# A change to a kernel

A Trainium2 kernel in Tile for eight cores. Each change is traced through the code before it is run; then its result is given, and at the end why.

## The inputs

From the reference program:

~~~python
kernel_name = 'mk_seq_preln_d1_jaxref_r8_8a84ef'
~~~

The reference program's inputs, by name, type and shape, before any split over the cores:

~~~text
L0_attn_x: bfloat16 [8, 512, 128]
L0_attn_W_qkv: bfloat16 [384, 128]
L0_attn_b_qkv: bfloat16 [384]
L0_attn_W_proj: bfloat16 [128, 128]
L0_attn_b_proj: bfloat16 [128]
L0_ffn_Wg: bfloat16 [128, 8]
L0_ffn_alpha: bfloat16 [8]
L0_ffn_ln_w: bfloat16 [8, 128]
L0_ffn_ln_b: bfloat16 [8, 128]
L0_ffn_fc1_w: bfloat16 [8, 128, 512]
L0_ffn_fc1_b: bfloat16 [8, 512]
L0_ffn_fc2_w: bfloat16 [8, 512, 128]
L0_ffn_fc2_b: bfloat16 [8, 128]
~~~

## The kernel

This version passes the check below.

~~~python
from concourse import mybir, bass
F32 = mybir.dt.float32
BF = mybir.dt.bfloat16
ALU = mybir.AluOpType
ACTF = mybir.ActivationFunctionType
ENG = mybir.EngineType
EPS = 1e-5
def input_shard_spec():
    return {"L0_attn_x": (("core_a", "core_b", "hbm"), None, None)}
def kernel(tc, ins, outs):
    nc = tc.nc
    out = outs[0]
    x_d = ins["L0_attn_x"]
    with (
        tc.sbuf_pool(name="const", bufs=1) as cp,
        tc.sbuf_pool(name="work", bufs=2) as wp,
        tc.sbuf_pool(name="pp", bufs=8) as ppool,
        tc.psum_pool(name="ps", bufs=2) as ps,
        tc.manual_schedule(engines={ENG.PE, ENG.Activation, ENG.DVE, ENG.Pool, ENG.SP}),
    ):
        x_sb = cp.tile([128, 4, 128], BF, name="x_sb")
        xv = x_d[0, :, :].rearrange("(i p) c -> p i c", p=128)
        wq_nat = cp.tile([128, 3, 128], BF, name="wq_nat")
        bqk = cp.tile([128, 3], BF, name="bqk")
        wp_nat = cp.tile([128, 128], BF, name="wp_nat")
        bv_b = cp.tile([128, 128], BF, name="bv_b")
        bp_b = cp.tile([128, 128], BF, name="bp_b")
        al_b = cp.tile([128, 8], BF, name="al_b")
        lnw = cp.tile([128, 8], BF, name="lnw")
        lnb = cp.tile([128, 8], BF, name="lnb")
        wg_sb = cp.tile([128, 8], BF, name="wg_sb")
        fc1n = cp.tile([128, 8, 512], BF, name="fc1n")
        fcb = [cp.tile([128, 512], BF, name=f"fcb{z}") for z in range(3)]
        fc2w = cp.tile([128, 8, 4, 128], BF, name="fc2w")
        fc2b = cp.tile([8, 128], BF, name="fc2b")
        dum = cp.tile([128, 512], BF, name="dum")
        nc.vector.memset(dum[:], 0.0)
        def load_fcb(e):
            nc.sync.dma_start(out=fcb[e % 3][127:128, :], in_=ins["L0_ffn_fc1_b"][e : e + 1, :])
        for z in range(3):
            nc.vector.memset(fcb[z][:], 0.0)
        with nc.allow_non_contiguous_dma(reason="small vectors"):
            nc.sync.dma_start(out=x_sb[:, 0:1, :], in_=xv[:, 0:1, :])
            nc.scalar.dma_start(out=x_sb[:, 1:2, :], in_=xv[:, 1:2, :])
            nc.scalar.dma_start(
                out=wq_nat[:],
                in_=ins["L0_attn_W_qkv"][:, :].rearrange("(a p) c -> p a c", p=128),
            )
            nc.sync.dma_start(out=x_sb[:, 2:4, :], in_=xv[:, 2:4, :])
            nc.scalar.dma_start(
                out=bqk[:], in_=ins["L0_attn_b_qkv"][:].rearrange("(a p) -> p a", p=128)
            )
            nc.sync.dma_start(
                out=bv_b[:],
                in_=ins["L0_attn_b_qkv"][256:384].unsqueeze(0).broadcast_to([128, 128]),
            )
            nc.sync.dma_start(out=lnw[:], in_=ins["L0_ffn_ln_w"][:, :].rearrange("e c -> c e"))
            nc.sync.dma_start(out=lnb[:], in_=ins["L0_ffn_ln_b"][:, :].rearrange("e c -> c e"))
            nc.sync.dma_start(out=wp_nat[:], in_=ins["L0_attn_W_proj"][:, :])
            nc.sync.dma_start(
                out=bp_b[:], in_=ins["L0_attn_b_proj"][:].unsqueeze(0).broadcast_to([128, 128])
            )
            nc.sync.dma_start(out=wg_sb[:], in_=ins["L0_ffn_Wg"][:, :])
            for z in range(3):
                load_fcb(z)
            for h in range(2):
                nc.sync.dma_start(
                    out=fc1n[:, 4 * h : 4 * h + 4, :],
                    in_=ins["L0_ffn_fc1_w"][4 * h : 4 * h + 4, :, :].rearrange("e c f -> c e f"),
                )
            nc.sync.dma_start(
                out=al_b[:], in_=ins["L0_ffn_alpha"][:].unsqueeze(0).broadcast_to([128, 8])
            )
            nc.sync.dma_start(out=fc2b[:], in_=ins["L0_ffn_fc2_b"][:, :])
            for h in range(4):
                nc.sync.dma_start(
                    out=fc2w[:, 2 * h : 2 * h + 2, :, :],
                    in_=ins["L0_ffn_fc2_w"][2 * h : 2 * h + 2, :, :].rearrange(
                        "e (j p) h -> p e j h", p=128
                    ),
                )
        nc.scalar.preload_act_table(ACTF.Exp)
        ident = cp.tile([128, 128], BF, name="ident")
        nc.gpsimd.memset(ident[:], 0.0)
        nc.gpsimd.affine_select(
            out=ident[:], in_=ident[:], compare_op=ALU.not_equal, fill=1.0, base=0,
            pattern=[[-1, 128]], channel_multiplier=1,
        )
        m8c = cp.tile([128, 8, 2], BF, name="m8c")
        nc.gpsimd.memset(m8c[:], 1.0)
        nc.gpsimd.affine_select(
            out=m8c[:], in_=m8c[:], compare_op=ALU.is_ge, fill=0.0, base=0,
            pattern=[[-8, 8], [-64, 2]], channel_multiplier=1,
        )
        nc.gpsimd.affine_select(
            out=m8c[:], in_=m8c[:], compare_op=ALU.is_ge, fill=0.0, base=7,
            pattern=[[8, 8], [64, 2]], channel_multiplier=-1,
        )
        nhalf = cp.tile([128, 4], F32, name="nhalf")
        nc.gpsimd.memset(nhalf[:], -0.5)
        m8s = cp.tile([128, 8], F32, name="m8s")
        nc.vector.reduce_sum(m8s[:], m8c[:], axis=mybir.AxisListType.X)
        m8 = cp.tile([128, 8, 128], BF, name="m8")
        nc.vector.tensor_copy(m8[:], m8s[:].unsqueeze(2).broadcast_to([128, 8, 128]))
        ffn_on = []
        def misc(shape, dt, nm):
            if ffn_on and nm != "y_ps":
                return ps.tile(shape, dt, name=nm, tag="o", bufs=1)
            return ps.tile(shape, dt, name=nm, tag="m", bufs=3)
        o_t = {}
        cur = [0, False]
        def new_o(i):
            o_t[i] = ps.tile([128, 512], F32, name="o_ps", tag="o", bufs=1)
            cur[0] = i
        def warm(n, cols=368):
            for _ in range(n):
                nc.tensor.matmul(
                    o_t[cur[0]][:, 144 : 144 + cols], dum[:, 0:128], dum[:, 0:cols],
                    start=not cur[1], stop=not cur[1], skip_group_check=True,
                )
        wT = cp.tile([128, 3, 128], BF, name="wT")
        pT = cp.tile([128, 128], BF, name="pT")
        xnT = cp.tile([128, 4, 128], BF, name="xnT")
        kT = cp.tile([128, 4, 128], BF, name="kT")
        qm = cp.tile([128, 4, 8, 128], BF, name="qm")
        vx = cp.tile([128, 4, 16, 9], BF, name="vx")
        xb = cp.tile([128, 4, 128], F32, name="xb")
        st1 = cp.tile([128, 4, 6], F32, name="st1")
        mv1 = cp.tile([128, 4, 2], F32, name="mv1")
        ve1 = cp.tile([128, 4], F32, name="ve1")
        rs1 = cp.tile([128, 4], F32, name="rs1")
        xn_t, xT_t, qk_t, v_t, qT_t = {}, {}, {}, {}, {}
        def w_transposes():
            wT_ps = misc([128, 3, 128], BF, "wT_ps")
            for a in range(3):
                nc.tensor.transpose(wT_ps[:, a, :], wq_nat[:, a, :], ident[:])
            nc.scalar.copy(wT[:], wT_ps[:])
        def stats_a(i, n=1):
            for k in range(i, i + n):
                nc.vector.bn_stats(st1[:, k, :], x_sb[:, k, :])
        def stats_b(i, n=1):
            for k in range(i, i + n):
                nc.vector.bn_aggr(mv1[:, k, :], st1[:, k, :])
            nc.vector.tensor_scalar_add(ve1[:, i : i + n], mv1[:, i : i + n, 1], EPS)
            nc.gpsimd.tensor_tensor(
                out=rs1[:, i : i + n], in0=ve1[:, i : i + n], in1=nhalf[:, 0:n], op=ALU.pow
            )
        def f_xn(i):
            xn = wp.tile([128, 128], BF, name="xn")
            nc.vector.tensor_scalar(
                out=xn[:], in0=x_sb[:, i, :], scalar1=mv1[:, i, 0:1], scalar2=rs1[:, i : i + 1],
                op0=ALU.subtract, op1=ALU.mult,
            )
            xn_t[i] = xn
        def f_T(i):
            xT_ps = misc([128, 128], BF, "xT_ps")
            nc.tensor.transpose(xT_ps[:], xn_t[i][:], ident[:])
            xT_t[i] = xT_ps
        def f_Tc(i, eng=None):
            if eng is nc.scalar:
                nc.scalar.copy(xnT[:, i, :], xT_t[i][:])
            else:
                nc.vector.tensor_copy(xnT[:, i, :], xT_t[i][:])
        def f_qk(i):
            q_ps = misc([128, 128], F32, "q_ps")
            nc.tensor.matmul(q_ps[:], wT[:, 0, :], xnT[:, i, :])
            k_ps = misc([128, 128], F32, "k_ps")
            nc.tensor.matmul(k_ps[:], wT[:, 1, :], xnT[:, i, :])
            qk_t[i] = (q_ps, k_ps)
        def f_v(i):
            v_ps = misc([128, 128], F32, "v_ps")
            nc.tensor.matmul(v_ps[:], xnT[:, i, :], wT[:, 2, :])
            v_t[i] = v_ps
        def f_kc(i, eng=None):
            if eng is nc.scalar:
                nc.scalar.activation(kT[:, i, :], qk_t[i][1][:], ACTF.Identity, bias=bqk[:, 1:2])
            else:
                nc.vector.tensor_scalar(
                    out=kT[:, i, :], in0=qk_t[i][1][:], scalar1=bqk[:, 1:2], scalar2=None,
                    op0=ALU.add,
                )
        def f_qc(i):
            qT = wp.tile([128, 128], BF, name="qT")
            nc.vector.tensor_scalar(
                out=qT[:], in0=qk_t[i][0][:], scalar1=bqk[:, 0:1], scalar2=None, op0=ALU.add,
            )
            qT_t[i] = qT
        def f_qm(i, a):
            nc.vector.tensor_tensor(
                out=qm[:, i, 4 * a : 4 * a + 4, :],
                in0=qT_t[i][:].unsqueeze(1).broadcast_to([128, 4, 128]),
                in1=m8[:, 4 * a : 4 * a + 4, :], op=ALU.mult,
            )
        def f_vc(i):
            nc.vector.tensor_tensor(
                out=vx[:, i, :, 0:8], in0=v_t[i][:].rearrange("p (h d) -> p h d", h=16),
                in1=bv_b[:].rearrange("p (h d) -> p h d", h=16), op=ALU.add,
            )
        d0 = cp.tile([128, 128], BF, name="d0")
        me = cp.tile([128, 8, 128], BF, name="me")
        iota8 = cp.tile([128, 8], F32, name="iota8")
        wgp = cp.tile([128, 8], BF, name="wgp")
        w1 = cp.tile([128, 8, 512], BF, name="w1")
        def prep_pool():
            nc.gpsimd.affine_select(
                out=d0[:], in_=ident[:], compare_op=ALU.is_gt, fill=-1.0, base=127,
                pattern=[[0, 128]], channel_multiplier=-1,
            )
            nc.gpsimd.memset(d0[:, 127:128], 0.0)
            nc.gpsimd.iota(
                iota8[:], pattern=[[1, 8]], base=0, channel_multiplier=0,
                allow_small_or_imprecise_dtypes=True,
            )
        def prep_me():
            nc.gpsimd.tensor_tensor(
                out=me[:], in0=d0[:].unsqueeze(1).broadcast_to([128, 8, 128]),
                in1=lnw[:].unsqueeze(2).broadcast_to([128, 8, 128]), op=ALU.mult,
            )
            nc.gpsimd.tensor_copy(me[:, :, 127:128], lnb[:].unsqueeze(2))
        def prep_xb(i):
            nc.gpsimd.tensor_tensor(out=xb[:, i, :], in0=x_sb[:, i, :], in1=bp_b[:], op=ALU.add)
        s_small, w1_t = {}, {}
        def small_pe():
            pT_ps = misc([128, 128], BF, "pT_ps")
            nc.tensor.transpose(pT_ps[:], wp_nat[:], ident[:])
            wgp_ps = misc([128, 8], F32, "wgp_ps")
            nc.tensor.matmul(wgp_ps[:], d0[:], wg_sb[:])
            s_small[0] = (pT_ps, wgp_ps)
        def small_dve():
            pT_ps, wgp_ps = s_small[0]
            nc.vector.tensor_copy(pT[:], pT_ps[:])
            nc.vector.tensor_copy(wgp[:], wgp_ps[:])
        def prep_pe(e):
            w1_ps = misc([128, 512], F32, "w1_ps")
            nc.tensor.matmul(w1_ps[:], me[:, e, :], fc1n[:, e, :])
            w1_t[e] = w1_ps
        def prep_dve(e):
            nc.vector.tensor_tensor(
                out=w1[:, e, :], in0=w1_t[e][:], in1=fcb[e % 3][:], op=ALU.add,
            )
            if e + 3 < 8:
                load_fcb(e + 3)
        hT = cp.tile([128, 4, 128], BF, name="hT")
        acc = cp.tile([128, 4, 128], F32, name="acc")
        comb = cp.tile([128, 4, 8], F32, name="comb")
        PAIRS = []
        for i in range(4):
            PAIRS.append((i, i))
            PAIRS += [(i, j) for j in range(i)]
        NP = len(PAIRS)
        s_t, p_t = {}, {}
        pv_n = [0] * 4
        def qk(k):
            p, a = divmod(k, 2)
            i, j = PAIRS[p]
            s_ps = ps.tile([128, 2, 4, 128], F32, name="s_ps", tag="s", bufs=2)
            for g in range(2):
                nc.tensor.matmul(
                    s_ps[:, g, :, :], kT[64 * g : 64 * g + 64, j, :],
                    qm[64 * g : 64 * g + 64, i, 4 * a : 4 * a + 4, :],
                    tile_position=(64 * g, 0),
                )
            s_t[p, a] = s_ps
        def ex(k):
            p, a = divmod(k, 2)
            i, j = PAIRS[p]
            p_sb = ppool.tile([128, 8, 128], BF, name="p_sb")
            nc.scalar.activation(
                p_sb[:], s_t.pop((p, a))[:].rearrange("p a b t -> p (a b) t"), ACTF.Exp,
                scale=8 ** -0.5,
            )
            if i == j:
                nc.gpsimd.affine_select(
                    out=p_sb[:], in_=p_sb[:], compare_op=ALU.is_ge, fill=0.0, base=0,
                    pattern=[[0, 8], [1, 128]], channel_multiplier=-1,
                )
            p_t[p, a] = p_sb
        def pv(k):
            p, a = divmod(k, 2)
            i, j = PAIRS[p]
            done = pv_n[i]
            pv_n[i] += 1
            if done == 0 and i > 0:
                new_o(i)
            cur[1] = True
            p_sb = p_t.pop((p, a))
            for n in range(8):
                h = (n // 4) * 8 + a * 4 + n % 4
                nc.tensor.matmul(
                    o_t[i][:, 9 * h : 9 * h + 9], p_sb[:, n, :], vx[:, j, h, :],
                    start=(done == 0 and n == 0), stop=(done == 2 * i + 1 and n == 7),
                    skip_group_check=True,
                )
        on_t, oT_t, oTs_t, pr_t, x1_t, mv_t, ab_t, rr_t, h_t, hT_t = ({} for _ in range(10))
        lg_t, c_t, cb_t, cTp_t, cT_t, fb_t, th_t = ({} for _ in range(7))
        def norm(i):
            o_ps = o_t[i][:, 0:144].rearrange("p (h d) -> p h d", h=16)
            rden = wp.tile([128, 16], F32, name="rden")
            nc.vector.reciprocal(rden[:], o_ps[:, :, 8])
            on = wp.tile([128, 16, 8], BF, name="on")
            nc.vector.tensor_tensor(
                out=on[:], in0=o_ps[:, :, 0:8],
                in1=rden[:].unsqueeze(2).broadcast_to([128, 16, 8]), op=ALU.mult,
            )
            on_t[i] = on
        def oT_pe(i):
            oT_t[i] = misc([128, 128], BF, "oT_ps")
            nc.tensor.transpose(oT_t[i][:], on_t[i][:].rearrange("p h d -> p (h d)"), ident[:])
        def oT_dve(i):
            oTs_t[i] = wp.tile([128, 128], BF, name="oT")
            nc.vector.tensor_copy(oTs_t[i][:], oT_t[i][:])
        def pr_pe(i):
            pr_t[i] = misc([128, 128], F32, "pr_ps")
            nc.tensor.matmul(pr_t[i][:], oTs_t[i][:], pT[:])
        def x1_dve(i):
            x1 = wp.tile([128, 128], F32, name="x1", bufs=4)
            nc.vector.tensor_tensor(out=x1[:], in0=pr_t[i][:], in1=xb[:, i, :], op=ALU.add)
            st = wp.tile([128, 6], F32, name="st")
            mv = wp.tile([128, 2], F32, name="mv", bufs=4)
            nc.vector.bn_stats(st[:], x1[:])
            nc.vector.bn_aggr(mv[:], st[:])
            ab = wp.tile([128, 2], F32, name="ab", bufs=4)
            nc.vector.tensor_scalar(
                out=ab[:, 0:1], in0=mv[:, 1:2], scalar1=1.0 + EPS, scalar2=EPS * EPS,
                op0=ALU.mult, op1=ALU.add,
            )
            nc.vector.tensor_scalar_add(ab[:, 1:2], mv[:, 1:2], EPS)
            x1_t[i], mv_t[i], ab_t[i] = x1, mv, ab
        def rr_pool(i):
            rr_t[i] = wp.tile([128, 2], F32, name="rr", bufs=4)
            nc.gpsimd.tensor_tensor(out=rr_t[i][:], in0=ab_t[i][:], in1=nhalf[:, 0:2], op=ALU.pow)
        def h_dve(i):
            rr, ab = rr_t[i], ab_t[i]
            h_sb = wp.tile([128, 128], BF, name="h_sb")
            nc.vector.tensor_scalar(
                out=h_sb[:], in0=x1_t[i][:], scalar1=mv_t[i][:, 0:1], scalar2=rr[:, 0:1],
                op0=ALU.subtract, op1=ALU.mult,
            )
            rat = wp.tile([128, 1], F32, name="rat", bufs=4)
            nc.vector.scalar_tensor_tensor(
                out=rat[:], in0=rr[:, 1:2], scalar=rr[:, 0:1], in1=ab[:, 0:1],
                op0=ALU.mult, op1=ALU.mult,
            )
            nc.vector.memset(h_sb[:, 127:128], 1.0)
            h_t[i] = (h_sb, rat)
        def hT_pe(i):
            hT_t[i] = misc([128, 128], BF, "hT_ps")
            nc.tensor.transpose(hT_t[i][:], h_t[i][0][:], ident[:])
        def hT_dve(i):
            nc.vector.tensor_copy(hT[:, i, :], hT_t[i][:])
        def lg_pe(i):
            lg_t[i] = misc([128, 8], F32, "lg_ps")
            nc.tensor.matmul(lg_t[i][:], hT[:, i, :], wgp[:])
        def gate_dve(i):
            lg = wp.tile([128, 8], F32, name="lg")
            nc.vector.tensor_copy(lg[:], lg_t[i][:])
            m8v = wp.tile([128, 8], F32, name="m8v")
            nc.vector.max(m8v[:], lg[:])
            ix = wp.tile([128, 8], mybir.dt.uint32, name="ix")
            nc.vector.max_index(ix[:], m8v[:], lg[:])
            dl = wp.tile([128, 1], F32, name="dl")
            nc.vector.scalar_tensor_tensor(
                out=dl[:], in0=m8v[:, 0:1], scalar=m8v[:, 1:2], in1=h_t[i][1][:],
                op0=ALU.subtract, op1=ALU.mult,
            )
            ixf = wp.tile([128, 2], F32, name="ixf")
            nc.vector.tensor_copy(ixf[:], ix[:, 0:2])
            c_t[i] = (dl, ixf)
        def comb_a(i):
            th = wp.tile([128, 1], F32, name="th")
            nc.scalar.activation(th[:], c_t[i][0][:], ACTF.Tanh, scale=0.5)
            th_t[i] = th
        def comb_p(i):
            ixf, th = c_t[i][1], th_t[i]
            ww = wp.tile([128, 2], F32, name="ww")
            nc.gpsimd.tensor_scalar(
                out=ww[:, 0:1], in0=th[:], scalar1=0.5, scalar2=0.5, op0=ALU.mult, op1=ALU.add
            )
            nc.gpsimd.tensor_scalar(
                out=ww[:, 1:2], in0=th[:], scalar1=-0.5, scalar2=0.5, op0=ALU.mult, op1=ALU.add
            )
            c1 = wp.tile([128, 8], F32, name="c1")
            c2 = wp.tile([128, 8], F32, name="c2")
            nc.gpsimd.tensor_scalar(
                out=c1[:], in0=iota8[:], scalar1=ixf[:, 0:1], scalar2=ww[:, 0:1],
                op0=ALU.is_equal, op1=ALU.mult,
            )
            nc.gpsimd.tensor_scalar(
                out=c2[:], in0=iota8[:], scalar1=ixf[:, 1:2], scalar2=ww[:, 1:2],
                op0=ALU.is_equal, op1=ALU.mult,
            )
            nc.gpsimd.tensor_tensor(out=c1[:], in0=c1[:], in1=c2[:], op=ALU.add)
            nc.gpsimd.tensor_tensor(out=comb[:, i, :], in0=c1[:], in1=al_b[:], op=ALU.mult)
            cb = wp.tile([128, 8], BF, name="cb")
            nc.gpsimd.tensor_copy(cb[:], comb[:, i, :])
            cb_t[i] = cb
        def cT_pe(i):
            cTp_t[i] = misc([8, 128], BF, "cT_ps")
            nc.tensor.transpose(cTp_t[i][:], cb_t[i][:], ident[:])
        def cT_dve(i):
            cT_t[i] = wp.tile([8, 128], BF, name="cT")
            nc.vector.tensor_copy(cT_t[i][:], cTp_t[i][:])
        def fb_pe(i):
            fb_t[i] = misc([128, 128], F32, "fb_ps")
            nc.tensor.matmul(fb_t[i][:], cT_t[i][:], fc2b[:])
        acc_at = {}
        def fb_dve(i):
            base = acc_at.get(i, x1_t[i][:])
            nc.vector.tensor_tensor(out=acc[:, i, :], in0=fb_t[i][:], in1=base, op=ALU.add)
            acc_at[i] = acc[:, i, :]
        mine = cp.tile([128, 4, 128], BF, name="mine")
        every = cp.tile([128, 4, 8, 128], BF, name="every")
        hp_t, a_t, y_t = {}, {}, {}
        def fc1(n):
            i, ep = divmod(n, 4)
            h_ps = ps.tile([128, 2, 4, 128], F32, name="h_ps", tag="s", bufs=2)
            for e2 in range(2):
                for j in range(4):
                    nc.tensor.matmul(
                        h_ps[:, e2, j, :], w1[:, 2 * ep + e2, 128 * j : 128 * j + 128],
                        hT[:, i, :],
                    )
            hp_t[n] = h_ps
        def gelu(n):
            a_sb = wp.tile([128, 2, 4, 128], BF, name="a_sb", bufs=3)
            nc.scalar.activation(
                a_sb[:].rearrange("p a b t -> p (a b t)"),
                hp_t.pop(n)[:].rearrange("p a b t -> p (a b t)"), ACTF.Gelu_apprx_tanh,
            )
            a_t[n] = a_sb
        def fc2(n):
            i, ep = divmod(n, 4)
            a_sb = a_t.pop(n)
            for e2 in range(2):
                y_ps = misc([128, 128], F32, "y_ps")
                for j in range(4):
                    nc.tensor.matmul(
                        y_ps[:], a_sb[:, e2, j, :], fc2w[:, 2 * ep + e2, j, :],
                        start=(j == 0), stop=(j == 3),
                    )
                y_t[n, e2] = y_ps
        def ffn_acc(n):
            i, ep = divmod(n, 4)
            for e2 in range(2):
                e = 2 * ep + e2
                nc.vector.scalar_tensor_tensor(
                    out=(mine if e == 7 else acc)[:, i, :], in0=y_t.pop((n, e2))[:],
                    scalar=comb[:, i, e : e + 1], in1=acc_at.get(i, x1_t[i][:]),
                    op0=ALU.mult, op1=ALU.add,
                )
                acc_at[i] = acc[:, i, :]
        new_o(0)
        warm(8)
        w_transposes()
        stats_a(0)
        stats_b(0)
        stats_a(1)
        stats_b(1)
        nc.gpsimd.memset(vx[:, :, :, 8:9], 1.0)
        f_xn(0)
        warm(5, 128)
        f_T(0)
        f_Tc(0, nc.scalar)
        warm(3, 128)
        stats_a(2, 2)
        f_qk(0)
        f_xn(1)
        stats_b(2, 2)
        prep_pool()
        prep_me()
        f_T(1)
        f_qc(0)
        f_kc(0, nc.scalar)
        f_Tc(1, nc.scalar)
        f_qm(0, 0)
        warm(2)
        qk(0)
        f_qm(0, 1)
        f_qk(1)
        qk(1)
        f_qc(1)
        f_kc(1)
        f_qm(1, 0)
        f_qm(1, 1)
        f_v(0)
        warm(3)
        NB = lambda f, *a: (lambda: f(*a))
        PE = {
            0: [NB(f_T, 2), NB(f_v, 1), NB(warm, 2)],
            1: [NB(f_qk, 2), NB(warm, 1)],
            2: [NB(warm, 1)],
            3: [NB(f_v, 2), NB(small_pe), NB(warm, 1)],
            4: [NB(prep_pe, 0), NB(warm, 1), NB(oT_pe, 0)],
            5: [NB(prep_pe, 1), NB(f_T, 3)],
            6: [NB(f_qk, 3), NB(warm, 1)],
            7: [NB(pr_pe, 0), NB(f_v, 3), NB(warm, 1)],
            8: [NB(prep_pe, 2), NB(warm, 1), NB(oT_pe, 1)],
            9: [NB(prep_pe, 3)],
            10: [NB(pr_pe, 1), NB(warm, 1)],
            11: [NB(prep_pe, 4), NB(hT_pe, 0)],
            12: [NB(prep_pe, 5), NB(lg_pe, 0)],
            13: [NB(warm, 1)],
            14: [NB(prep_pe, 6), NB(warm, 1), NB(oT_pe, 2), NB(hT_pe, 1)],
            15: [NB(lg_pe, 1), NB(pr_pe, 2), NB(warm, 1)],
            16: [NB(prep_pe, 7)],
            17: [NB(warm, 2)],
            18: [NB(hT_pe, 2), NB(cT_pe, 0), NB(warm, 2)],
            19: [NB(lg_pe, 2), NB(fb_pe, 0), NB(warm, 2)],
        }
        DV = {
            0: [NB(f_vc, 0), NB(f_Tc, 2)],
            1: [NB(f_qc, 2), NB(f_kc, 2), NB(f_vc, 1)],
            2: [NB(f_qm, 2, 0), NB(f_qm, 2, 1)],
            3: [NB(norm, 0), NB(f_vc, 2), NB(small_dve), NB(prep_xb, 0), NB(prep_xb, 1)],
            4: [NB(prep_dve, 0), NB(oT_dve, 0)],
            5: [NB(prep_dve, 1), NB(f_Tc, 3)],
            6: [NB(f_qc, 3), NB(f_kc, 3)],
            7: [NB(norm, 1), NB(f_vc, 3), NB(f_qm, 3, 0), NB(x1_dve, 0), NB(rr_pool, 0)],
            8: [NB(oT_dve, 1), NB(f_qm, 3, 1), NB(prep_dve, 2), NB(prep_xb, 2), NB(prep_xb, 3)],
            9: [NB(prep_dve, 3)],
            10: [NB(h_dve, 0), NB(x1_dve, 1), NB(rr_pool, 1)],
            11: [NB(prep_dve, 4), NB(hT_dve, 0)],
            12: [NB(prep_dve, 5), NB(gate_dve, 0)],
            13: [NB(norm, 2), NB(h_dve, 1)],
            14: [NB(prep_dve, 6), NB(oT_dve, 2), NB(hT_dve, 1)],
            15: [NB(gate_dve, 1), NB(x1_dve, 2), NB(comb_p, 0), NB(rr_pool, 2)],
            16: [NB(prep_dve, 7)],
            17: [NB(h_dve, 2)],
            18: [NB(hT_dve, 2), NB(cT_dve, 0), NB(comb_p, 1)],
            19: [NB(gate_dve, 2), NB(fb_dve, 0)],
        }
        AC = {15: [NB(comb_a, 0)], 18: [NB(comb_a, 1)]}
        PV_AT = {5: 4, 6: 3, 9: 8, 10: 7, 15: 14, 16: 13}
        for k in range(20):
            for f in AC.get(k, []):
                f()
            ex(k)
            if k == 0:
                f_xn(2)
            if k + 2 < 20:
                qk(k + 2)
            else:
                fc1(k - 18)
            if k >= 2 and k not in (4, 8, 14):
                pv(PV_AT.get(k, k - 2))
            if k == 3:
                f_xn(3)
            for f in PE[k]:
                f()
            if k in (4, 8, 14):
                pv(k - 2)
            for f in DV[k]:
                f()
        pv(18)
        pv(19)
        norm(3)
        ffn_on.append(1)
        FPE = {
            0: [NB(cT_pe, 1)],
            1: [NB(oT_pe, 3)],
            2: [NB(pr_pe, 3)],
            3: [NB(fb_pe, 1)],
            5: [NB(hT_pe, 3)],
            6: [NB(lg_pe, 3)],
            7: [NB(cT_pe, 2)],
            8: [NB(fb_pe, 2)],
            12: [NB(cT_pe, 3)],
            13: [NB(fb_pe, 3)],
        }
        FDV = {
            0: [NB(cT_dve, 1)],
            1: [NB(oT_dve, 3)],
            2: [NB(x1_dve, 3), NB(rr_pool, 3)],
            4: [NB(fb_dve, 1), NB(h_dve, 3)],
            5: [NB(hT_dve, 3)],
            6: [NB(gate_dve, 3)],
            7: [NB(cT_dve, 2)],
            9: [NB(fb_dve, 2)],
            12: [NB(cT_dve, 3)],
            14: [NB(fb_dve, 3)],
        }
        FAC = {2: [NB(comb_a, 2), NB(comb_p, 2)], 9: [NB(comb_a, 3), NB(comb_p, 3)]}
        ov = out[:, :, :].rearrange("b (i p) c -> i p b c", p=128)
        with tc.collective(
            replica_groups=[list(range(8))], shared_outs=[every[:]], sems=4
        ) as cc:
            for n in range(16):
                for f in FAC.get(n, []):
                    f()
                gelu(n)
                if n + 2 < 16:
                    fc1(n + 2)
                fc2(n)
                for f in FPE.get(n, []):
                    f()
                ffn_acc(n)
                for f in FDV.get(n, []):
                    f()
                if n % 4 == 3:
                    i = n // 4
                    inc = cc.remote_dma_broadcast_einops(
                        every[:, i, :, :], mine[:, i, :], remote_sem=cc.sems[i],
                        repeat="R p f -> S p R f",
                    )
                    cc.wait_inc(cc.sems[i], inc, acquire=[every[:, i, :, :]])
                    nc.sync.dma_start(out=ov[i], in_=every[:, i, :, :])
~~~

## The check

Each version is built for the chip and then run in the instruction-level simulator with its race detector on. The run must end, and the outputs must be finite and agree with the reference within bounds. A version can fail by a data race, a semaphore race, a deadlock, NaN or inf, wrong values, a read of memory that it has not written, or a refusal by the build. The simulator fills memory that was never written with NaN and refuses most reads of bytes that still belong to an earlier tile. Tile gives a tile its slot at its first write; tiles of one tag take their slots in the order in which the code first writes them, while other ready work may be reordered; a deadlock over slots is found when the kernel is built. The race detector takes semaphore waits and drains, with what follows from them, as order. Queue order serves between TensorE's matmuls and transposes, except in the row-tile case below; on another engine it does not order a compute instruction's write after an earlier compute instruction's read, whatever the distance. It also counts as data races, when nothing orders them, two engines on one PSUM bank and 32-partition quadrant, reads included; two matmuls from different row tiles of one tiling mode into one bank and quadrant; and two Pool instructions in which different Q7 cores both read or both write the same 16 partitions, the cores being counted from each operand's start partition. A wait on an engine's compute instruction covers its earlier compute instructions. Most reads of SBUF or PSUM bytes last written under another tensor's name are refused, padding included.

## Change 1, to the kernel above

~~~diff
--- before.py
+++ after.py
@@ -32,7 +32,8 @@
         fc1n = cp.tile([128, 8, 512], BF, name="fc1n")
         fcb = [cp.tile([128, 512], BF, name=f"fcb{z}") for z in range(3)]
         fc2w = cp.tile([128, 8, 4, 128], BF, name="fc2w")
-        fc2b = cp.tile([8, 128], BF, name="fc2b")
+        fc2b = cp.tile([128, 128], BF, name="fc2b")
+        cbp = [cp.tile([128, 128], BF, name=f"cbp{z}") for z in range(4)]
         dum = cp.tile([128, 512], BF, name="dum")
         nc.vector.memset(dum[:], 0.0)
         def load_fcb(e):
@@ -71,7 +72,6 @@
             nc.sync.dma_start(
                 out=al_b[:], in_=ins["L0_ffn_alpha"][:].unsqueeze(0).broadcast_to([128, 8])
             )
-            nc.sync.dma_start(out=fc2b[:], in_=ins["L0_ffn_fc2_b"][:, :])
             for h in range(4):
                 nc.sync.dma_start(
                     out=fc2w[:, 2 * h : 2 * h + 2, :, :],
@@ -96,7 +96,7 @@
             out=m8c[:], in_=m8c[:], compare_op=ALU.is_ge, fill=0.0, base=7,
             pattern=[[8, 8], [64, 2]], channel_multiplier=-1,
         )
-        nhalf = cp.tile([128, 4], F32, name="nhalf")
+        nhalf = cp.tile([128, 2], F32, name="nhalf")
         nc.gpsimd.memset(nhalf[:], -0.5)
         m8s = cp.tile([128, 8], F32, name="m8s")
         nc.vector.reduce_sum(m8s[:], m8c[:], axis=mybir.AxisListType.X)
@@ -127,7 +127,6 @@
         xb = cp.tile([128, 4, 128], F32, name="xb")
         st1 = cp.tile([128, 4, 6], F32, name="st1")
         mv1 = cp.tile([128, 4, 2], F32, name="mv1")
-        ve1 = cp.tile([128, 4], F32, name="ve1")
         rs1 = cp.tile([128, 4], F32, name="rs1")
         xn_t, xT_t, qk_t, v_t, qT_t = {}, {}, {}, {}, {}
         def w_transposes():
@@ -141,9 +140,9 @@
         def stats_b(i, n=1):
             for k in range(i, i + n):
                 nc.vector.bn_aggr(mv1[:, k, :], st1[:, k, :])
-            nc.vector.tensor_scalar_add(ve1[:, i : i + n], mv1[:, i : i + n, 1], EPS)
-            nc.gpsimd.tensor_tensor(
-                out=rs1[:, i : i + n], in0=ve1[:, i : i + n], in1=nhalf[:, 0:n], op=ALU.pow
+            nc.gpsimd.tensor_scalar(
+                out=rs1[:, i : i + n], in0=mv1[:, i : i + n, 1], scalar1=EPS, scalar2=-0.5,
+                op0=ALU.add, op1=ALU.pow,
             )
         def f_xn(i):
             xn = wp.tile([128, 128], BF, name="xn")
@@ -201,7 +200,16 @@
         iota8 = cp.tile([128, 8], F32, name="iota8")
         wgp = cp.tile([128, 8], BF, name="wgp")
         w1 = cp.tile([128, 8, 512], BF, name="w1")
+        epa = cp.tile([128, 2], F32, name="epa")
+        epb = cp.tile([128, 2], F32, name="epb")
         def prep_pool():
+            nc.gpsimd.memset(fc2b[:], 0.0)
+            for z in range(4):
+                nc.gpsimd.memset(cbp[z][:], 0.0)
+            nc.gpsimd.memset(epa[:, 0:1], 1.0 + EPS)
+            nc.gpsimd.memset(epa[:, 1:2], 1.0)
+            nc.gpsimd.memset(epb[:, 0:1], EPS * EPS)
+            nc.gpsimd.memset(epb[:, 1:2], EPS)
             nc.gpsimd.affine_select(
                 out=d0[:], in_=ident[:], compare_op=ALU.is_gt, fill=-1.0, base=127,
                 pattern=[[0, 128]], channel_multiplier=-1,
@@ -211,6 +219,8 @@
                 iota8[:], pattern=[[1, 8]], base=0, channel_multiplier=0,
                 allow_small_or_imprecise_dtypes=True,
             )
+        def load_fc2b():
+            nc.sync.dma_start(out=fc2b[0:8, :], in_=ins["L0_ffn_fc2_b"][:, :])
         def prep_me():
             nc.gpsimd.tensor_tensor(
                 out=me[:], in0=d0[:].unsqueeze(1).broadcast_to([128, 8, 128]),
@@ -293,16 +303,18 @@
                 )
         on_t, oT_t, oTs_t, pr_t, x1_t, mv_t, ab_t, rr_t, h_t, hT_t = ({} for _ in range(10))
         lg_t, c_t, cb_t, cTp_t, cT_t, fb_t, th_t = ({} for _ in range(7))
-        def norm(i):
-            o_ps = o_t[i][:, 0:144].rearrange("p (h d) -> p h d", h=16)
-            rden = wp.tile([128, 16], F32, name="rden")
-            nc.vector.reciprocal(rden[:], o_ps[:, :, 8])
-            on = wp.tile([128, 16, 8], BF, name="on")
+        rd_t, st_t, dl_t, ix_t = {}, {}, {}, {}
+        def o_view(i):
+            return o_t[i][:, 0:144].rearrange("p (h d) -> p h d", h=16)
+        def rden(i):
+            rd_t[i] = wp.tile([128, 16], F32, name="rden")
+            nc.vector.reciprocal(rd_t[i][:], o_view(i)[:, :, 8])
+        def on_dve(i):
+            on_t[i] = wp.tile([128, 16, 8], BF, name="on")
             nc.vector.tensor_tensor(
-                out=on[:], in0=o_ps[:, :, 0:8],
-                in1=rden[:].unsqueeze(2).broadcast_to([128, 16, 8]), op=ALU.mult,
-            )
-            on_t[i] = on
+                out=on_t[i][:], in0=o_view(i)[:, :, 0:8],
+                in1=rd_t[i][:].unsqueeze(2).broadcast_to([128, 16, 8]), op=ALU.mult,
+            )
         def oT_pe(i):
             oT_t[i] = misc([128, 128], BF, "oT_ps")
             nc.tensor.transpose(oT_t[i][:], on_t[i][:].rearrange("p h d -> p (h d)"), ident[:])
@@ -312,66 +324,66 @@
         def pr_pe(i):
             pr_t[i] = misc([128, 128], F32, "pr_ps")
             nc.tensor.matmul(pr_t[i][:], oTs_t[i][:], pT[:])
-        def x1_dve(i):
-            x1 = wp.tile([128, 128], F32, name="x1", bufs=4)
-            nc.vector.tensor_tensor(out=x1[:], in0=pr_t[i][:], in1=xb[:, i, :], op=ALU.add)
-            st = wp.tile([128, 6], F32, name="st")
-            mv = wp.tile([128, 2], F32, name="mv", bufs=4)
-            nc.vector.bn_stats(st[:], x1[:])
-            nc.vector.bn_aggr(mv[:], st[:])
+        def x1a(i):
+            x1_t[i] = wp.tile([128, 128], F32, name="x1", bufs=4)
+            nc.vector.tensor_tensor(out=x1_t[i][:], in0=pr_t[i][:], in1=xb[:, i, :], op=ALU.add)
+        def x1b(i):
+            st_t[i] = wp.tile([128, 6], F32, name="st")
+            nc.vector.bn_stats(st_t[i][:], x1_t[i][:])
+        def x1c(i):
+            mv_t[i] = wp.tile([128, 2], F32, name="mv", bufs=4)
+            nc.vector.bn_aggr(mv_t[i][:], st_t[i][:])
+        def rr_pool(i):
             ab = wp.tile([128, 2], F32, name="ab", bufs=4)
-            nc.vector.tensor_scalar(
-                out=ab[:, 0:1], in0=mv[:, 1:2], scalar1=1.0 + EPS, scalar2=EPS * EPS,
+            nc.gpsimd.scalar_tensor_tensor(
+                out=ab[:], in0=epa[:], scalar=mv_t[i][:, 1:2], in1=epb[:],
                 op0=ALU.mult, op1=ALU.add,
             )
-            nc.vector.tensor_scalar_add(ab[:, 1:2], mv[:, 1:2], EPS)
-            x1_t[i], mv_t[i], ab_t[i] = x1, mv, ab
-        def rr_pool(i):
+            ab_t[i] = ab
             rr_t[i] = wp.tile([128, 2], F32, name="rr", bufs=4)
-            nc.gpsimd.tensor_tensor(out=rr_t[i][:], in0=ab_t[i][:], in1=nhalf[:, 0:2], op=ALU.pow)
+            nc.gpsimd.tensor_tensor(out=rr_t[i][:], in0=ab[:], in1=nhalf[:], op=ALU.pow)
         def h_dve(i):
-            rr, ab = rr_t[i], ab_t[i]
             h_sb = wp.tile([128, 128], BF, name="h_sb")
             nc.vector.tensor_scalar(
-                out=h_sb[:], in0=x1_t[i][:], scalar1=mv_t[i][:, 0:1], scalar2=rr[:, 0:1],
+                out=h_sb[:], in0=x1_t[i][:], scalar1=mv_t[i][:, 0:1], scalar2=rr_t[i][:, 0:1],
                 op0=ALU.subtract, op1=ALU.mult,
             )
-            rat = wp.tile([128, 1], F32, name="rat", bufs=4)
-            nc.vector.scalar_tensor_tensor(
-                out=rat[:], in0=rr[:, 1:2], scalar=rr[:, 0:1], in1=ab[:, 0:1],
-                op0=ALU.mult, op1=ALU.mult,
-            )
             nc.vector.memset(h_sb[:, 127:128], 1.0)
-            h_t[i] = (h_sb, rat)
+            h_t[i] = h_sb
         def hT_pe(i):
             hT_t[i] = misc([128, 128], BF, "hT_ps")
-            nc.tensor.transpose(hT_t[i][:], h_t[i][0][:], ident[:])
+            nc.tensor.transpose(hT_t[i][:], h_t[i][:], ident[:])
         def hT_dve(i):
             nc.vector.tensor_copy(hT[:, i, :], hT_t[i][:])
         def lg_pe(i):
             lg_t[i] = misc([128, 8], F32, "lg_ps")
             nc.tensor.matmul(lg_t[i][:], hT[:, i, :], wgp[:])
         def gate_dve(i):
-            lg = wp.tile([128, 8], F32, name="lg")
-            nc.vector.tensor_copy(lg[:], lg_t[i][:])
-            m8v = wp.tile([128, 8], F32, name="m8v")
-            nc.vector.max(m8v[:], lg[:])
-            ix = wp.tile([128, 8], mybir.dt.uint32, name="ix")
-            nc.vector.max_index(ix[:], m8v[:], lg[:])
-            dl = wp.tile([128, 1], F32, name="dl")
-            nc.vector.scalar_tensor_tensor(
-                out=dl[:], in0=m8v[:, 0:1], scalar=m8v[:, 1:2], in1=h_t[i][1][:],
+            m8v = wp.tile([128, 8], F32, name="m8v", bufs=4)
+            nc.vector.max(m8v[:], lg_t[i][:])
+            ix_t[i] = wp.tile([128, 8], mybir.dt.uint32, name="ix", bufs=4)
+            nc.vector.max_index(ix_t[i][:], m8v[:], lg_t[i][:])
+            c_t[i] = m8v
+        def dl_pool(i):
+            rr, m8v = rr_t[i], c_t[i]
+            rat = wp.tile([128, 1], F32, name="rat")
+            nc.gpsimd.scalar_tensor_tensor(
+                out=rat[:], in0=rr[:, 1:2], scalar=rr[:, 0:1], in1=ab_t[i][:, 0:1],
+                op0=ALU.mult, op1=ALU.mult,
+            )
+            dl_t[i] = wp.tile([128, 1], F32, name="dl", bufs=4)
+            nc.gpsimd.scalar_tensor_tensor(
+                out=dl_t[i][:], in0=m8v[:, 0:1], scalar=m8v[:, 1:2], in1=rat[:],
                 op0=ALU.subtract, op1=ALU.mult,
             )
-            ixf = wp.tile([128, 2], F32, name="ixf")
-            nc.vector.tensor_copy(ixf[:], ix[:, 0:2])
-            c_t[i] = (dl, ixf)
         def comb_a(i):
             th = wp.tile([128, 1], F32, name="th")
-            nc.scalar.activation(th[:], c_t[i][0][:], ACTF.Tanh, scale=0.5)
+            nc.scalar.activation(th[:], dl_t[i][:], ACTF.Tanh, scale=0.5)
             th_t[i] = th
         def comb_p(i):
-            ixf, th = c_t[i][1], th_t[i]
+            th = th_t[i]
+            ixf = wp.tile([128, 2], F32, name="ixf")
+            nc.gpsimd.tensor_copy(ixf[:], ix_t[i][:, 0:2])
             ww = wp.tile([128, 2], F32, name="ww")
             nc.gpsimd.tensor_scalar(
                 out=ww[:, 0:1], in0=th[:], scalar1=0.5, scalar2=0.5, op0=ALU.mult, op1=ALU.add
@@ -391,14 +403,12 @@
             )
             nc.gpsimd.tensor_tensor(out=c1[:], in0=c1[:], in1=c2[:], op=ALU.add)
             nc.gpsimd.tensor_tensor(out=comb[:, i, :], in0=c1[:], in1=al_b[:], op=ALU.mult)
-            cb = wp.tile([128, 8], BF, name="cb")
-            nc.gpsimd.tensor_copy(cb[:], comb[:, i, :])
-            cb_t[i] = cb
+            nc.gpsimd.tensor_copy(cbp[i][:, 0:8], comb[:, i, :])
         def cT_pe(i):
-            cTp_t[i] = misc([8, 128], BF, "cT_ps")
-            nc.tensor.transpose(cTp_t[i][:], cb_t[i][:], ident[:])
+            cTp_t[i] = misc([128, 128], BF, "cT_ps")
+            nc.tensor.transpose(cTp_t[i][:], cbp[i][:], ident[:])
         def cT_dve(i):
-            cT_t[i] = wp.tile([8, 128], BF, name="cT")
+            cT_t[i] = wp.tile([128, 128], BF, name="cT")
             nc.vector.tensor_copy(cT_t[i][:], cTp_t[i][:])
         def fb_pe(i):
             fb_t[i] = misc([128, 128], F32, "fb_ps")
@@ -423,10 +433,13 @@
             hp_t[n] = h_ps
         def gelu(n):
             a_sb = wp.tile([128, 2, 4, 128], BF, name="a_sb", bufs=3)
-            nc.scalar.activation(
-                a_sb[:].rearrange("p a b t -> p (a b t)"),
-                hp_t.pop(n)[:].rearrange("p a b t -> p (a b t)"), ACTF.Gelu_apprx_tanh,
-            )
+            h_ps = hp_t.pop(n)
+            for lo, hi in [(0, 1), (1, 2)] if n == 15 else [(0, 2)]:
+                nc.scalar.activation(
+                    a_sb[:, lo:hi, :, :].rearrange("p a b t -> p (a b t)"),
+                    h_ps[:, lo:hi, :, :].rearrange("p a b t -> p (a b t)"),
+                    ACTF.Gelu_apprx_tanh,
+                )
             a_t[n] = a_sb
         def fc2(n):
             i, ep = divmod(n, 4)
@@ -466,7 +479,6 @@
         f_qk(0)
         f_xn(1)
         stats_b(2, 2)
-        prep_pool()
         prep_me()
         f_T(1)
         f_qc(0)
@@ -489,47 +501,48 @@
             0: [NB(f_T, 2), NB(f_v, 1), NB(warm, 2)],
             1: [NB(f_qk, 2), NB(warm, 1)],
             2: [NB(warm, 1)],
-            3: [NB(f_v, 2), NB(small_pe), NB(warm, 1)],
+            3: [NB(f_v, 2), NB(warm, 1)],
             4: [NB(prep_pe, 0), NB(warm, 1), NB(oT_pe, 0)],
-            5: [NB(prep_pe, 1), NB(f_T, 3)],
-            6: [NB(f_qk, 3), NB(warm, 1)],
+            5: [NB(f_T, 3), NB(prep_pe, 1)],
+            6: [NB(f_qk, 3), NB(small_pe), NB(warm, 1)],
             7: [NB(pr_pe, 0), NB(f_v, 3), NB(warm, 1)],
             8: [NB(prep_pe, 2), NB(warm, 1), NB(oT_pe, 1)],
             9: [NB(prep_pe, 3)],
             10: [NB(pr_pe, 1), NB(warm, 1)],
-            11: [NB(prep_pe, 4), NB(hT_pe, 0)],
-            12: [NB(prep_pe, 5), NB(lg_pe, 0)],
-            13: [NB(warm, 1)],
-            14: [NB(prep_pe, 6), NB(warm, 1), NB(oT_pe, 2), NB(hT_pe, 1)],
+            11: [NB(prep_pe, 4)],
+            12: [NB(hT_pe, 0), NB(prep_pe, 5)],
+            13: [NB(lg_pe, 0), NB(warm, 1)],
+            14: [NB(prep_pe, 6), NB(hT_pe, 1), NB(oT_pe, 2)],
             15: [NB(lg_pe, 1), NB(pr_pe, 2), NB(warm, 1)],
             16: [NB(prep_pe, 7)],
             17: [NB(warm, 2)],
-            18: [NB(hT_pe, 2), NB(cT_pe, 0), NB(warm, 2)],
-            19: [NB(lg_pe, 2), NB(fb_pe, 0), NB(warm, 2)],
+            18: [NB(hT_pe, 2), NB(cT_pe, 0), NB(warm, 1)],
+            19: [NB(lg_pe, 2)],
         }
         DV = {
             0: [NB(f_vc, 0), NB(f_Tc, 2)],
             1: [NB(f_qc, 2), NB(f_kc, 2), NB(f_vc, 1)],
             2: [NB(f_qm, 2, 0), NB(f_qm, 2, 1)],
-            3: [NB(norm, 0), NB(f_vc, 2), NB(small_dve), NB(prep_xb, 0), NB(prep_xb, 1)],
+            3: [NB(rden, 0), NB(f_vc, 2), NB(on_dve, 0), NB(prep_xb, 0), NB(prep_xb, 1)],
             4: [NB(prep_dve, 0), NB(oT_dve, 0)],
-            5: [NB(prep_dve, 1), NB(f_Tc, 3)],
-            6: [NB(f_qc, 3), NB(f_kc, 3)],
-            7: [NB(norm, 1), NB(f_vc, 3), NB(f_qm, 3, 0), NB(x1_dve, 0), NB(rr_pool, 0)],
-            8: [NB(oT_dve, 1), NB(f_qm, 3, 1), NB(prep_dve, 2), NB(prep_xb, 2), NB(prep_xb, 3)],
+            5: [NB(f_Tc, 3), NB(prep_dve, 1)],
+            6: [NB(f_qc, 3), NB(f_kc, 3), NB(small_dve), NB(prep_pool), NB(load_fc2b)],
+            7: [NB(rden, 1), NB(f_vc, 3), NB(on_dve, 1), NB(f_qm, 3, 0)],
+            8: [NB(x1a, 0), NB(oT_dve, 1), NB(x1b, 0), NB(f_qm, 3, 1), NB(x1c, 0),
+                NB(rr_pool, 0), NB(prep_dve, 2), NB(prep_xb, 2), NB(prep_xb, 3)],
             9: [NB(prep_dve, 3)],
-            10: [NB(h_dve, 0), NB(x1_dve, 1), NB(rr_pool, 1)],
-            11: [NB(prep_dve, 4), NB(hT_dve, 0)],
-            12: [NB(prep_dve, 5), NB(gate_dve, 0)],
-            13: [NB(norm, 2), NB(h_dve, 1)],
-            14: [NB(prep_dve, 6), NB(oT_dve, 2), NB(hT_dve, 1)],
-            15: [NB(gate_dve, 1), NB(x1_dve, 2), NB(comb_p, 0), NB(rr_pool, 2)],
-            16: [NB(prep_dve, 7)],
+            10: [NB(h_dve, 0), NB(x1a, 1)],
+            11: [NB(x1b, 1), NB(prep_dve, 4), NB(x1c, 1), NB(rr_pool, 1)],
+            12: [NB(hT_dve, 0), NB(prep_dve, 5)],
+            13: [NB(rden, 2), NB(h_dve, 1), NB(on_dve, 2), NB(gate_dve, 0)],
+            14: [NB(prep_dve, 6), NB(hT_dve, 1), NB(oT_dve, 2), NB(dl_pool, 0)],
+            15: [NB(gate_dve, 1), NB(x1a, 2)],
+            16: [NB(x1b, 2), NB(prep_dve, 7), NB(x1c, 2), NB(comb_p, 0), NB(rr_pool, 2), NB(dl_pool, 1)],
             17: [NB(h_dve, 2)],
             18: [NB(hT_dve, 2), NB(cT_dve, 0), NB(comb_p, 1)],
-            19: [NB(gate_dve, 2), NB(fb_dve, 0)],
+            19: [NB(gate_dve, 2), NB(dl_pool, 2)],
         }
-        AC = {15: [NB(comb_a, 0)], 18: [NB(comb_a, 1)]}
+        AC = {16: [NB(comb_a, 0)], 18: [NB(comb_a, 1)]}
         PV_AT = {5: 4, 6: 3, 9: 8, 10: 7, 15: 14, 16: 13}
         for k in range(20):
             for f in AC.get(k, []):
@@ -543,7 +556,7 @@
                 fc1(k - 18)
             if k >= 2 and k not in (4, 8, 14):
                 pv(PV_AT.get(k, k - 2))
-            if k == 3:
+            if k == 4:
                 f_xn(3)
             for f in PE[k]:
                 f()
@@ -553,33 +566,36 @@
                 f()
         pv(18)
         pv(19)
-        norm(3)
+        rden(3)
+        on_dve(3)
         ffn_on.append(1)
         FPE = {
-            0: [NB(cT_pe, 1)],
+            0: [NB(fb_pe, 0)],
             1: [NB(oT_pe, 3)],
             2: [NB(pr_pe, 3)],
-            3: [NB(fb_pe, 1)],
-            5: [NB(hT_pe, 3)],
-            6: [NB(lg_pe, 3)],
-            7: [NB(cT_pe, 2)],
-            8: [NB(fb_pe, 2)],
+            3: [NB(cT_pe, 1)],
+            5: [NB(fb_pe, 1)],
+            6: [NB(hT_pe, 3)],
+            7: [NB(lg_pe, 3)],
+            8: [NB(cT_pe, 2)],
+            9: [NB(fb_pe, 2)],
             12: [NB(cT_pe, 3)],
             13: [NB(fb_pe, 3)],
         }
         FDV = {
-            0: [NB(cT_dve, 1)],
-            1: [NB(oT_dve, 3)],
-            2: [NB(x1_dve, 3), NB(rr_pool, 3)],
-            4: [NB(fb_dve, 1), NB(h_dve, 3)],
-            5: [NB(hT_dve, 3)],
-            6: [NB(gate_dve, 3)],
-            7: [NB(cT_dve, 2)],
+            1: [NB(fb_dve, 0), NB(oT_dve, 3)],
+            2: [NB(x1a, 3)],
+            3: [NB(x1b, 3), NB(x1c, 3), NB(rr_pool, 3), NB(cT_dve, 1)],
+            4: [NB(h_dve, 3)],
+            5: [NB(fb_dve, 1)],
+            6: [NB(hT_dve, 3)],
+            7: [NB(gate_dve, 3), NB(dl_pool, 3)],
+            8: [NB(cT_dve, 2)],
             9: [NB(fb_dve, 2)],
             12: [NB(cT_dve, 3)],
             14: [NB(fb_dve, 3)],
         }
-        FAC = {2: [NB(comb_a, 2), NB(comb_p, 2)], 9: [NB(comb_a, 3), NB(comb_p, 3)]}
+        FAC = {2: [NB(comb_a, 2), NB(comb_p, 2)], 10: [NB(comb_a, 3), NB(comb_p, 3)]}
         ov = out[:, :, :].rearrange("b (i p) c -> i p b c", p=128)
         with tc.collective(
             replica_groups=[list(range(8))], shared_outs=[every[:]], sems=4
~~~

### Trace

1. The hunks, in order.
 - `fc2b` grows to [128,128]; four tiles `cbp0..3` appear; the early `fc2b` DMA goes.
 - `nhalf` shrinks to [128,2]; `ve1` goes; `stats_b` uses one Pool `tensor_scalar` with EPS and -0.5.
 - `prep_pool` gains memsets of `fc2b`, `cbp`, `epa`, `epb`; `load_fc2b` is new.
 - `norm` splits into `rden` and `on_dve`; `x1_dve` splits into `x1a/b/c`; `ab`, `rat` and `dl` move to Pool; `gate_dve` reads the logits in PSUM.
 - `comb_p` converts `ix` and writes `cbp[i]`; `cT_pe` and `cT_dve` become 128 wide.
 - `gelu(15)` is split in two.
 - The prologue call `prep_pool()` is deleted; it reappears in `DV[6]`. The PE, DV, AC, FPE, FDV and FAC tables are reordered (tags "m", "o").

2. `fc2b` and `cbp`. Pool writes `memset(fc2b[:], 0.0)` in `prep_pool`, and `load_fc2b`, next in `DV[6]`, writes rows 0 to 7. The overlapping writes are tracked by Tile, so the DMA waits on the memset. `fb_pe` first reads at n = 0, far later. `cbp[i]` gets columns 0 to 7 from `comb_p(0)` at k = 16, and `cT_pe(0)` reads at k = 18. The rest is zero, so rows 8 to 127 of `cT` multiply zero rows of `fc2b`. This closes within those lines.

3. `stats_b`: `in0=mv1[:, i:i+n, 1]` and `out=rs1[:, i:i+n]` are both [128,n], in SBUF. The result is (var + EPS)^-0.5, as before. `nhalf[:]` is now used only in `rr_pool`, where `ab` is [128,2]. Shapes match.

4. `rr_pool`: `epa` = (1+EPS, 1), `epb` = (EPS², EPS), so `ab` = (var(1+EPS)+EPS², var+EPS), the same two values as before. All operands are SBUF, so the Pool's ban on PSUM is respected. The four memsets stand in `prep_pool` at k = 6, and the first `rr_pool(0)` is in `DV[8]`, so they precede it on Pool and Tile orders them.

5. `prep_pool` also writes `d0` and `iota8`. Who reads `d0`, and when? The lines are:
 - `prep_me`: `in0=d0[:].unsqueeze(1).broadcast_to([128, 8, 128])`, on Pool, output `me`.
 - `small_pe`: `nc.tensor.matmul(wgp_ps[:], d0[:], wg_sb[:])`.
 
 `prep_me()` still stands in the prologue, between `stats_b(2, 2)` and `f_T(1)`, before the k loop. The hunk removes just the `prep_pool()` line above it.

6. Is there any other writer of `d0`? The tile line `d0 = cp.tile([128, 128], BF, name="d0")` writes nothing. The only writes are `affine_select(out=d0[:], in_=ident[:], ...)` and `memset(d0[:, 127:128], 0.0)`, both inside `prep_pool`. `prep_pool` is now called once, from `DV[6]`, after six whole trips of the loop.

7. Could scheduling repair the order? Dependencies are formed in code order: a read coded before a write is at most a write-after-read edge, making the write wait for the read. Pool is also among the engines of `tc.manual_schedule`. So the read of all 128×128 elements of `d0` comes before either write on every schedule. As a slot is given at the first write, the read even precedes the slot.

8. What follows if the read is executed: `me` columns 0 to 126 are products of unwritten `d0` bytes and `lnw`; only column 127 is overwritten from `lnb`. `prep_pe(0)` in `PE[4]` multiplies `me[:, 0, :]` into `w1_ps` at k = 4, still before k = 6. Every `w1` row would be NaN. The read itself is met first.

9. `small_pe` at k = 6: `PE[6]` runs before `DV[6]` in the same trip, so its matmul on `d0` is also coded ahead of `prep_pool`. This is a second read of the same unwritten tile. `iota8` is safe: its first reader is `comb_p(0)` at k = 16.

10. Tag "m", three slots, from k = 5: xT3 A, w1_1 B, q3 C, k3 A, pT B, wgp C. k3 needs `f_Tc(3)` in `DV[5]`, pT needs `prep_dve(1)` in `DV[5]`, and wgp needs `f_qc(3)`, first in `DV[6]`. Then pr0 A, v3 B, w1_2 C, oT1 A; oT1 needs `x1a(0)`, first in `DV[8]`. Later w1_3 B, pr1 C, w1_4 A, hT0 B, w1_5 C, lg0 A, w1_6 B, hT1 C, oT2 A; oT2 needs `gate_dve(0)` from `DV[13]`. lg1 B, pr2 C, w1_7 A, hT2 B, cT0 C and lg2 A follow with their readers one trip earlier. No cycle is found.

11. Tag "o", one slot: `fb_pe(0)` at n = 0 waits for `on_dve(3)`, already coded. `oT_pe(3)` at n = 1 waits for `fb_dve(0)`, which stands behind `ffn_acc(1)` on DVE; that needs `fc2(1)`, issued before `oT_pe(3)` on PE. No cycle. pr3 (n=2), cT1 (n=3), fb1 (n=5), hT3 (n=6), lg3 (n=7), cT2 (n=8) and fb2 (n=9) each find the preceding reader coded earlier.

12. The gate: `max_index` takes `m8v` from SBUF and the logits from PSUM, a single PSUM tensor input, which meets the Trainium skill's limit for VectorE. `dl_pool(0)` in `DV[14]` follows `gate_dve(0)` and precedes `comb_a(0)` at k = 16. `gelu(15)` writes `a_sb` in two halves, each one bank's worth of `h_ps`, covering all of it. `fb_dve(0)` now runs after `ffn_acc(1)` and uses `acc_at[0]`, so its sum is kept.

13. Weighing: the one certain fault is `prep_me()` reading `d0` before its only writer `prep_pool` at k = 6, with `small_pe` as a second instance. It precedes any NaN in `w1` or in an output and does not depend on timing. The forecast is a read of never-written memory; a NaN report, or a build complaint about a tile without a slot, are the lesser possibilities.

Verdict before the run: it reads memory that it has not written, or goes out of bounds (chance of passing: 2 in 100).

### Result

The version was refused by the build.

~~~text
AssertionError: tensor_scalar on nc.gpsimd: op0=add and op1=pow must each be one of bypass, add, subtract, mult, max, min, is_equal, is_gt, is_ge, is_le, is_lt, the Pool engine's TENSOR_SCALAR op set (neuron-cc: NCC_IXCG966 "Instruction engine check failed (Pool)"; a bit-vector op pair is a Vector-engine-only form there, NCC_IBIR766). not_equal and the bit-vector ops run on nc.vector.tensor_scalar; divide, pow, mod and abs_max on neither engine's tensor_scalar
~~~

## Trying a fix

The message refuses a Pool `tensor_scalar` with `op0=add` and `op1=pow`: `pow` is outside the listed op set. The new call in `stats_b` is the only printed Pool `tensor_scalar` with that pair; `comb_p` uses listed ops. Step 3 checked its shapes and value, not its ops. Moving it to `nc.vector.tensor_scalar` would not help, as the message bars `pow` there too. A repair can split the pair: a Pool `mult` and `add` into `ve1`, then the Pool `tensor_tensor` with `pow` that the passing kernel used. With n at most 2, `nhalf` stays wide enough. Steps 5, 6 and 9 found a separate fault in `d0`. Writing `d0` and `iota8` in a prologue function ahead of `prep_me` cures it, while the new memsets stay in `DV[6]`.

~~~diff
--- before.py
+++ after.py
@@ -128,4 +128,5 @@
         st1 = cp.tile([128, 4, 6], F32, name="st1")
         mv1 = cp.tile([128, 4, 2], F32, name="mv1")
+        ve1 = cp.tile([128, 4], F32, name="ve1")
         rs1 = cp.tile([128, 4], F32, name="rs1")
         xn_t, xT_t, qk_t, v_t, qT_t = {}, {}, {}, {}, {}
@@ -142,6 +143,9 @@
                 nc.vector.bn_aggr(mv1[:, k, :], st1[:, k, :])
             nc.gpsimd.tensor_scalar(
-                out=rs1[:, i : i + n], in0=mv1[:, i : i + n, 1], scalar1=EPS, scalar2=-0.5,
-                op0=ALU.add, op1=ALU.pow,
+                out=ve1[:, i : i + n], in0=mv1[:, i : i + n, 1], scalar1=1.0, scalar2=EPS,
+                op0=ALU.mult, op1=ALU.add,
+            )
+            nc.gpsimd.tensor_tensor(
+                out=rs1[:, i : i + n], in0=ve1[:, i : i + n], in1=nhalf[:, 0:n], op=ALU.pow
             )
         def f_xn(i):
@@ -211,4 +215,5 @@
             nc.gpsimd.memset(epb[:, 0:1], EPS * EPS)
             nc.gpsimd.memset(epb[:, 1:2], EPS)
+        def prep_d0():
             nc.gpsimd.affine_select(
                 out=d0[:], in_=ident[:], compare_op=ALU.is_gt, fill=-1.0, base=127,
@@ -480,4 +485,5 @@
         f_xn(1)
         stats_b(2, 2)
+        prep_d0()
         prep_me()
         f_T(1)
~~~

Both Pool forms already stand in the passing kernel, and the factor 1.0 leaves the variance unchanged. `d0` is now written before `prep_me` and `small_pe`, and `iota8` before `comb_p`. `ve1` holds only 16 bytes per partition. The first refusal may hide another: `scalar_tensor_tensor` on Pool, in `rr_pool` and `dl_pool`, has no precedent in the passing kernel, nor has `max` reading PSUM. The slot orders recounted show no cycle. That leaves a moderate risk. Chance of passing: 66 in 100.

The patched version was refused by the build.

~~~text
ValueError: I-487: Engine Pool is invalid for TensorScalarPtr instruction. Must be DVE. A scalar_tensor_tensor runs only on the Vector engine (DVE), and the compiler refuses the program. Use nc.vector.scalar_tensor_tensor
~~~

### A second try, on top of the first

The first try's patch passed the point of its refusal, and a fault that it hid now shows; the run does not yet test the order of `d0`. The message says that `scalar_tensor_tensor` runs only on the Vector engine. The change placed three on `nc.gpsimd`: `ab` in `rr_pool`, `rat` and `dl` in `dl_pool`. To keep the work on Pool, each can take a `tensor_scalar` form. `ab` becomes two column writes, var·(1 + EPS) + EPS² and var·1 + EPS, in the immediate form of `ww` in `comb_p`; `epa` and `epb` then have no reader and go. For `rat` and `dl`, `in1` is [128,1], so it can be `scalar2` beside the pointer `scalar1`, as `comb_p` does for `c1`. Their ops, `mult` and `subtract`, are in the set that the first message listed.

~~~diff
--- before.py
+++ after.py
@@ -205,14 +205,8 @@
         wgp = cp.tile([128, 8], BF, name="wgp")
         w1 = cp.tile([128, 8, 512], BF, name="w1")
-        epa = cp.tile([128, 2], F32, name="epa")
-        epb = cp.tile([128, 2], F32, name="epb")
         def prep_pool():
             nc.gpsimd.memset(fc2b[:], 0.0)
             for z in range(4):
                 nc.gpsimd.memset(cbp[z][:], 0.0)
-            nc.gpsimd.memset(epa[:, 0:1], 1.0 + EPS)
-            nc.gpsimd.memset(epa[:, 1:2], 1.0)
-            nc.gpsimd.memset(epb[:, 0:1], EPS * EPS)
-            nc.gpsimd.memset(epb[:, 1:2], EPS)
         def prep_d0():
             nc.gpsimd.affine_select(
@@ -341,6 +335,10 @@
         def rr_pool(i):
             ab = wp.tile([128, 2], F32, name="ab", bufs=4)
-            nc.gpsimd.scalar_tensor_tensor(
-                out=ab[:], in0=epa[:], scalar=mv_t[i][:, 1:2], in1=epb[:],
+            nc.gpsimd.tensor_scalar(
+                out=ab[:, 0:1], in0=mv_t[i][:, 1:2], scalar1=1.0 + EPS, scalar2=EPS * EPS,
+                op0=ALU.mult, op1=ALU.add,
+            )
+            nc.gpsimd.tensor_scalar(
+                out=ab[:, 1:2], in0=mv_t[i][:, 1:2], scalar1=1.0, scalar2=EPS,
                 op0=ALU.mult, op1=ALU.add,
             )
@@ -373,11 +371,11 @@
             rr, m8v = rr_t[i], c_t[i]
             rat = wp.tile([128, 1], F32, name="rat")
-            nc.gpsimd.scalar_tensor_tensor(
-                out=rat[:], in0=rr[:, 1:2], scalar=rr[:, 0:1], in1=ab_t[i][:, 0:1],
+            nc.gpsimd.tensor_scalar(
+                out=rat[:], in0=rr[:, 1:2], scalar1=rr[:, 0:1], scalar2=ab_t[i][:, 0:1],
                 op0=ALU.mult, op1=ALU.mult,
             )
             dl_t[i] = wp.tile([128, 1], F32, name="dl", bufs=4)
-            nc.gpsimd.scalar_tensor_tensor(
-                out=dl_t[i][:], in0=m8v[:, 0:1], scalar=m8v[:, 1:2], in1=rat[:],
+            nc.gpsimd.tensor_scalar(
+                out=dl_t[i][:], in0=m8v[:, 0:1], scalar1=m8v[:, 1:2], scalar2=rat[:],
                 op0=ALU.subtract, op1=ALU.mult,
             )
~~~

No Pool `scalar_tensor_tensor` is left, and the new calls use instruction forms that `comb_p` already passes with, on SBUF operands of type F32. The values of `ab`, `rat` and `dl` are unchanged, and the space total falls. What stays unproven is `max` and `max_index` reading the logits in PSUM, and the simulated order of the moved work. The recounted slot orders close, so a pass is the likelier end. Chance of passing: 82 in 100.

The patched version passed the check.

The pass confirms the form and values of the patched Pool lines, and the `prep_d0` order; it was not run on a chip. The patch cures all three faults. It gives up the one-instruction forms in `stats_b` and `rr_pool`, the tiles `epa` and `epb`, and the move of the `d0` and `iota8` work to `DV[6]`. No run tested the `prep_d0` hunk alone, so its need rests on the trace.

## Why change 1 failed

The first message settles legality by the pair of instruction and op. Before the change, `pow` stood only in `nc.gpsimd.tensor_tensor`, in `stats_b` and `rr_pool`, which the passing kernel shows to be accepted; that protected these lines.

The second message gives another rule: `scalar_tensor_tensor` belongs to the Vector engine alone. Before the change `rat` and `dl` used it there, and `ab` was made by two Vector instructions with immediates. A [128,1] tensor operand fits a Pool `tensor_scalar` as a pointer scalar, so the work could stay on Pool.

The third fault, the read of `d0`, never surfaced, because the build stopped first. Its rule is the check's own: memory must be written before it is read. The prologue call of `prep_pool` ahead of `prep_me` had kept it; `prep_d0` restores that order.

On a chip. The build refuses this version, so no program exists and nothing reaches a chip.

The trace in hindsight. Step 3 went wrong. It checked the shapes and memory of the new `stats_b` instruction and its value, and closed, without asking whether an op accepted by Pool's `tensor_tensor` is accepted by its `tensor_scalar`. The diff showed a form that no line of the passing kernel uses, which made legality an open question; the set itself is stated only by the message. Step 4 likewise tested the Pool `scalar_tensor_tensor` only for values and PSUM, and step 12 passed over the two in `dl_pool`. The second run refused that instruction on Pool.

Steps 5, 6, 7 and 9 hold: the ordering fault of `d0` is real, though no run reached it. Step 8 overstated the effect: row 127 of `w1` comes from column 127 of `me`, which is copied from `lnb`, so only rows 0 to 126 would be NaN. Step 10 was loose in placing the last readers one trip earlier: that of the slot of `w1_7` is two trips earlier, and those for `hT2`, `cT0` and `lg2` are three, which does not harm its conclusion. Step 13 ranked the read first, although a refusal when the instruction is created comes before any simulated read.

To carry over. When a change moves work to Pool or folds two instructions into one `nc.gpsimd.tensor_scalar`, check that Pool has the instruction at all, and check op0 and op1 each against its op set for that instruction; `pow` accepted in `tensor_tensor` does not carry over, and `scalar_tensor_tensor` runs only on the Vector engine.
